# A change to a kernel

A Trainium2 kernel in Tile. Each change is traced through the code before it is run; then its result is given, and at the end why.

## The kernel

This version passes the check below. Parts that the changes do not touch are left out, as marked.

~~~python
import base64
import zlib
from array import array
from contextlib import ExitStack
import concourse.bass as bass
import concourse.tile as tile
from concourse import mybir
from concourse._compat import with_exitstack
from concourse.masks import make_identity
F32 = mybir.dt.float32
F16 = mybir.dt.float16
I32 = mybir.dt.int32
I16 = mybir.dt.int16
U8 = mybir.dt.uint8
AF = mybir.ActivationFunctionType
ALU = mybir.AluOpType
AX = mybir.AxisListType
P = 128
LN_EPS = 1e-5
EPS = 1e-8
NEG = -1e30
LN2 = 0.6931471805599453
PE, DVE, ACT, POOL, DMA = "PE", "DVE", "ACT", "POOL", "DMA"
class Buffer:
    def __init__(self, plan, pool, tag, shape, dtype, bufs, name, bound):
        self.make = lambda: pool.tile(shape, dtype, tag=tag, name=name, bufs=bufs)
        self.ap, self.name = None, name
        self.tag = tag if bound else None
        if bound:
            plan.slots[tag] = bufs
        self.writes, self.reads = [], []
        self.ops = []
    def __call__(self):
        if self.ap is None:
            self.ap = self.make()
        return self.ap
class Plan:
    SLOT, PATIENCE, IN_FLIGHT = 200, 100, 8
    LANDS, TABLE, COOLS, WARMS = 910, 1283, 1500, 3000
    TURNS = 6
    MOVES = ()
    LOOSE = {"mm"}
    PRICE = {PE: 0, DVE: 4, ACT: 2, POOL: 1, DMA: 0}
    LAGS = {
        PE: {PE: 3, DVE: 200, ACT: 200, POOL: 200, DMA: 150},
        DVE: {PE: 176, DVE: 127, ACT: 160, POOL: 155, DMA: 150},
        ACT: {PE: 180, DVE: 110, ACT: 143, POOL: 130, DMA: 150},
        POOL: {PE: 150, DVE: 74, ACT: 61, POOL: 88, DMA: 100},
        DMA: {PE: 35, DVE: 0, ACT: 0, POOL: 0, DMA: 100},
    }
    def __init__(self):
        self.ops, self.slots, self.buffers = [], {}, []
    def buffer(self, pool, tag, shape, dtype, bufs, name, bound=True):
        b = Buffer(self, pool, tag, shape, dtype, bufs, name, bound)
        self.buffers.append(b)
        return b
    def view(self, make, name):
        b = Buffer(self, None, None, None, None, 1, name, False)
        b.make = make
        self.buffers.append(b)
        return b
    def op(self, engine, cost, run, writes, reads, table=None, other=()):
        me = len(self.ops)
        deps = set()
        pair = lambda x: x if isinstance(x, tuple) else (x, None)
        meets = lambda a, b: a is None or b is None or a == b
        for b, part in map(pair, reads):
            deps.update(o for q, o in b.writes if meets(part, q))
            b.reads.append((part, me))
            b.ops.append(me)
        for b, part in map(pair, writes):
            deps.update(o for q, o in b.writes + b.reads if meets(part, q) and o != me)
            b.writes.append((part, me))
            b.ops.append(me)
        tiles = {id(b): b for b, _ in map(pair, [*writes, *reads])}.values()
        self.ops.append(Op([(engine, cost, run), *other], deps, [b for b in tiles if b.tag], table))
        for d in deps:
            self.ops[d].users.append(me)
        return me
# ... lines 80 to 91 left out
        run = Schedule(self)
        open_ops = {}
        def opens(i):
            open_ops[i] = [run.ready(i, way) for way in range(len(ops[i].ways))]
# ... lines 96 to 123 left out
        for _ in ops:
# ... lines 125 to 143 left out
    def replay(self, sequence, ways):
        run = Schedule(self)
        for i in sequence:
            if not run.add(i, ways[i]):
                return None
        return run
    def backward(self, run):
        ops = self.ops
        heirs = {id(run.before[id(b)]): b for b in self.buffers if run.before.get(id(b))}
        top = max(run.ends)
        late = [0] * len(ops)
        busy = {e: [] for e in (PE, DVE, ACT, POOL, DMA, None)}
        def latest(engine, at, cost):
            k = 0
            for k, (begin, end) in enumerate([*busy[engine], (-1e9, -1e9)]):
                if begin >= at:
                    continue
                if end <= at - cost:
                    break
                at = min(at, begin)
            busy[engine].insert(k, (at - cost, at))
            return at - cost
# ... lines 166 to 181 left out
        run = self.forward(weight, bias)
# ... lines 183 to 194 left out
    def order(self):
        run = self.known() or self.new()
        self.plan = run.ways, run.starts, run.ends, run
        return sorted(range(len(self.ops)), key=lambda o: (run.starts[o], o)), run.ways
    def known(self):
        codes = array("H", zlib.decompress(base64.b85decode("".join(ORDER.split()))))
        if len(codes) != len(self.ops):
            return None
        ways = [0] * len(codes)
        for c in codes:
            ways[c >> 2] = c & 3
        return self.replay([c >> 2 for c in codes], ways)
# ... lines 207 to 210 left out
        for turn in range(self.TURNS):
# ... lines 212 to 214 left out
        run, weight = best
# ... lines 216 to 219 left out
    def shake(self, seed, weight, bias):
        def rnd(n):
            nonlocal seed
            seed = (seed * 1103515245 + 12345) & 0x7FFFFFFF
            return (seed >> 8) % n
# ... lines 225 to 234 left out
        for i, w in enumerate(weight):
            if first <= w < first + width:
                if kind < 2:
                    weight[i] += rnd(2 * most + 1) - most
                elif len(bias[i]) > 1:
                    for k in range(len(bias[i])):
                        if rnd(8) == 0:
                            bias[i][k] = rnd(2 * most + 1) - most
class Schedule:
    def __init__(self, plan):
        self.plan = plan
        n = len(plan.ops)
        self.ways, self.begins, self.starts, self.ends = ([None] * n for _ in range(4))
        self.free = dict.fromkeys((PE, DVE, ACT, POOL, DMA), 0)
        self.landing, self.wires, self.table, self.cold = [], 0, None, plan.WARMS
        self.slots = {t: [None] * k for t, k in plan.slots.items()}
        self.todo = {id(b): len(set(b.ops)) for b in plan.buffers}
        self.from_, self.until, self.before = {}, {}, {}
    def vacant(self, tag):
        return sorted(
            (self.until[id(b)] if b else 0, k)
            for k, b in enumerate(self.slots[tag]) if b is None or self.todo[id(b)] == 0
        )
    def ready(self, i, way):
        ops, engine = self.plan.ops, self.plan.ops[i].ways[way][0]
        lags = self.plan.LAGS
        return max(
            (self.ends[d] + lags[ops[d].ways[self.ways[d]][0]][engine] for d in ops[i].deps),
            default=0,
        )
    def may_issue(self):
        n = self.plan.IN_FLIGHT
        return self.landing[-n] if len(self.landing) >= n else 0
    def add(self, i, way):
        plan = self.plan
        o = plan.ops[i]
        engine, cost, _ = o.ways[way]
        at = max(self.free[engine], self.ready(i, way))
        for b in o.tiles:
            if id(b) not in self.from_:
                got = self.vacant(b.tag)
                if not got:
                    return False
                until, k = got[0]
                self.before[id(b)] = self.slots[b.tag][k]
                self.slots[b.tag][k] = b
                self.from_[id(b)] = until + plan.SLOT
            at = max(at, self.from_[id(b)])
        if engine == DMA:
            at = max(at, self.may_issue())
        begin = at
        if engine == DMA:
            self.free[DMA] = at + cost[0]
            self.wires = max(self.wires, self.free[DMA] + cost[1]) + cost[2]
            end = self.wires + plan.LANDS
            self.landing.append(end)
        else:
            if engine == ACT and o.table and o.table != self.table:
                at += plan.TABLE if self.table else 0
                self.table = o.table
            if engine == PE:
                if at - self.free[PE] > plan.COOLS:
                    self.cold = at + plan.WARMS
                if at < self.cold:
                    cost = min(2 * cost, cost + self.cold - at)
            end = self.free[engine] = at + cost
        self.ways[i], self.begins[i], self.starts[i], self.ends[i] = way, begin, at, end
        for b in o.tiles:
            self.todo[id(b)] -= 1
            self.until[id(b)] = max(self.until.get(id(b), 0), end)
        return True
class Op:
    def __init__(self, ways, deps, tiles, table):
        self.ways, self.deps, self.tiles, self.table, self.users = ways, deps, tiles, table, []
ORDER = """
c$@<O00001
"""
BIG, HI = 8, 1
TURNED = ((0, 1, 2, 3), ())
Z_TURNED = (0, 1, 2, 3)
AHEAD = 0
@with_exitstack
def kernel_body(
    ctx: ExitStack,
    tc: tile.TileContext,
    x: bass.AP,
    mem: bass.AP,
    mask: bass.AP,
    w1: bass.AP,
    g1: bass.AP,
# ... lines 325 to 329 left out
):
    nc = tc.nc
    B, S, D = x.shape
    M = mem.shape[1]
    H = w1.shape[0]
    NC = S // P
    ND = D // P
    NH = H // P
    HC = 512
    HW = 1024
    NW = H // HW
    NK = 4
    const = ctx.enter_context(tc.tile_pool(name="const", bufs=1))
    big = ctx.enter_context(tc.tile_pool(name="big", bufs=BIG))
    small = ctx.enter_context(tc.tile_pool(name="small", bufs=6))
    fp = ctx.enter_context(tc.tile_pool(name="fp", bufs=2))
    att = ctx.enter_context(tc.tile_pool(name="att", bufs=2))
    ps_mm = ctx.enter_context(tc.tile_pool(name="ps_mm", bufs=3, space=bass.MemoryType.PSUM))
    ps_o = ctx.enter_context(tc.tile_pool(name="ps_o", bufs=1, space=bass.MemoryType.PSUM))
    ps_a = ctx.enter_context(tc.tile_pool(name="ps_a", bufs=1, space=bass.MemoryType.PSUM))
    V, A, G, T, Q = nc.vector, nc.scalar, nc.gpsimd, nc.tensor, nc.sync
    plan = Plan()
    op = plan.op
    def fixed(name, shape, dtype=F32):
        return plan.buffer(const, name, shape, dtype, 1, name, bound=False)
    def few(name, n, key, dtype=F32, bufs=6):
        return plan.buffer(small, name, [P, n], dtype, bufs, f"{name}_{key}", bound=False)
    def bcast(ap, shape):
        return ap.rearrange("p (n o) -> p n o", o=1).broadcast_to(shape)
    def tiny(run, writes, reads, pool=True):
        op(DVE, 70, lambda: run(V), writes, reads,
           other=[(POOL, 170, lambda: run(G))] if pool else ())
    ident, ident_h = fixed("ident", [P, P]), fixed("ident_h", [P, P], F16)
    mean_w, ones = fixed("mean_w", [P, P]), fixed("ones", [1, P])
    neg_half = fixed("neg_half", [P, NC])
    means = fixed("means", [P, 3])
    alpha = fixed("alpha", [P, 3])
    mask_u8 = fixed("mask_u8", [P, B, M], U8)
    mask_bias = fixed("mask_bias", [P, B, M])
    valid = fixed("valid", [P, B])
    g_bc, g3_bc = fixed("g_bc", [P, 2, D]), fixed("g3_bc", [P, H])
    w1T, w2T = (
        fixed(name, [P, NK, HC // P * ND, P], F16) for name in ("w1T", "w2T"))
    w3T = fixed("w3T", [P, NH, D], F16)
    def constants():
        op(POOL, 400, lambda: make_identity(nc, ident()), [ident], [])
        op(POOL, 3400,
           lambda: G.dma_start(
               mask_u8().rearrange("p b m -> p (b m)"),
               mask.rearrange("b m -> (b m)").partition_broadcast(P)),
           [mask_u8], [])
        op(DVE, 150, lambda: V.memset(mean_w(), 1.0 / (H * D)), [mean_w], [])
        op(DVE, 150, lambda: V.memset(ones(), 1.0), [ones], [])
        op(DVE, 20, lambda: V.memset(neg_half(), -0.5), [neg_half], [])
        op(DVE, 140, lambda: V.tensor_copy(ident_h(), ident()), [ident_h], [ident])
    def masks():
        keep = plan.buffer(att, "t", [P, B, M], F32, 2, "keep")
        op(DVE, 335, lambda: V.tensor_copy(keep(), mask_u8()), [keep], [mask_u8])
        op(DVE, 335,
           lambda: V.tensor_scalar(mask_bias(), keep(), -NEG, NEG, ALU.mult, ALU.add),
           [mask_bias], [keep])
        op(DVE, 602, lambda: V.tensor_reduce(valid(), keep(), AX.X, ALU.max), [valid], [keep])
    def rsqrt(dst, src, n, writes, reads):
        op(POOL, 300 + 165 * n,
           lambda: G.tensor_tensor(dst(), src(), neg_half()[:, :n], ALU.pow),
           writes, [*reads, neg_half])
    def flip(dst, src, dst_of, src_of, n, rows, name, on_pe):
        if not on_pe:
            op(DMA, (1244, 6, 900 * n * rows // 1024),
               lambda: Q.dma_start_transpose(dst_of(), src_of()), [dst], src if isinstance(src, list) else [src])
            return
        pt = plan.buffer(ps_mm, "mm", [P, n, rows], F16, 3, f"pt_{name}")
        def turn():
            for i in range(n):
                T.transpose(
                    pt()[:, i, :], src_of()[:, i * P : (i + 1) * P], ident_h()[:rows, :rows]
                )
        op(PE, 107 * n, turn, [pt], [*(src if isinstance(src, list) else [src]), ident_h])
        op(DVE, 62 + n * rows * 11 // 21, lambda: V.tensor_copy(dst_of(), pt()), [dst], [pt],
           other=[(ACT, 60 + n * rows * 5 // 6, lambda: A.copy(dst_of(), pt()))])
    raw = {}
    def load_w(i):
        w = (w1, w2, w3)[i]
        def load(k):
            t = raw[i, k]
            if i < 2:
                rows = w[k * (H // NK) : (k + 1) * (H // NK), :]
                Q.dma_start(
                    t().rearrange("p (j d) -> p j d", d=D), rows.rearrange("(j p) d -> p j d", p=P)
                )
            else:
                Q.dma_start(t(), w[k * P : (k + 1) * P, :])
        for k in range(NK):
            if i == 1 and k < NK // 2:
                raw[i, k] = plan.view(
                    lambda k=k: w3T()[:, NH // 2 * k : NH // 2 * (k + 1), :]
                    .rearrange("p n d -> p (n d)").bitcast(F32), f"raw_{i}_{k}")
            else:
                raw[i, k] = plan.buffer(big, "big", [P, H], F32, BIG, f"raw_{i}_{k}")
            op(DMA, (475, 650, 2913), lambda k=k: load(k), [raw[i, k]], [])
    stat = {}
    def measure_w(i):
        pieces = [(k, 0, H) for k in range(NK - 1)]
        pieces += [(NK - 1, at, H // 2) for at in (0, H // 2)]
        part = few("part", NK + 1, i)
        before = [raw[1, k] for k in range(NK // 2)] if i == 2 else []
        pm = plan.buffer(ps_o, "o", [P, 1], F32, 1, f"pm_{i}")
        for n, (k, at, width) in enumerate(pieces):
            t = lambda k=k, at=at, width=width: raw[i, k]()[:, at : at + width]
            if i < 2:
                junk, place = lambda k=k: w2T()[:, k, :, :].rearrange("p r t -> p (r t)"), (w2T, k)
            else:
                junk = lambda k=k: w3T()[:, NK * k : NK * (k + 1), :].rearrange("p n d -> p (n d)")
                place = (w3T, (k,))
            op(ACT, 150 + width * 5 // 6,
               lambda n=n, t=t, junk=junk, width=width: A.activation(
                   junk()[:, :width], t(), AF.Abs, accum_out=part()[:, n : n + 1]),
               [(part, n), place, *before], [raw[i, k]],
               other=[(DVE, 68 + width * 25 // 24,
                       lambda n=n, t=t: V.tensor_reduce(
                           part()[:, n : n + 1], t(), AX.X, ALU.add,
                           apply_absolute_value=True))])
            op(PE, 100,
               lambda n=n: T.matmul(
                   pm(), mean_w(), part()[:, n : n + 1],
                   start=(n == 0), stop=(n == len(pieces) - 1)),
               [pm], [mean_w, (part, n)])
            if at == 0:
                yield
        ws = few("ws", 1, i)
        op(DVE, 70, lambda: V.tensor_scalar(ws(), pm(), EPS, None, ALU.add), [ws], [pm])
        op(DVE, 75, lambda: V.reciprocal(ws(), ws()), [ws], [])
        op(DVE, 70, lambda: V.tensor_copy(means()[:, i : i + 1], pm()), [(means, i)], [pm])
        stat[i] = ws
        yield
    def quantise_w(i):
        ws = stat[i]
        for k in range(NK):
            t = raw[i, k]
            q = place = plan.buffer(fp, "hT", [P, H], F16, 3, f"tq_{i}_{k}")
            op(ACT, 1893,
               lambda t=t, q=q: A.activation(
                   q().bitcast(I16), t(), AF.Tanh, scale=ws()),
               [place], [t, ws])
            op(DVE, 602, lambda q=q: V.tensor_copy(q(), q().bitcast(I16)), [place], [],
               other=[(POOL, 1950,
                       lambda q=q: G.tensor_scalar(
                           q(), q().bitcast(I16), 1.0, 0.0, ALU.mult, ALU.add))])
            if i < 2 and k not in TURNED[i]:
                wT = (w1T, w2T)[i]
                op(DMA, (2140, 6, 1800),
                   lambda k=k, q=q, wT=wT: Q.dma_start_transpose(wT()[:, k, :, :], q()),
                   [(wT, k)], [place])
            elif i < 2:
                pt = plan.buffer(ps_mm, "mm", [P, H], F16, 3, f"pw_{i}_{k}")
                def turn(q=q, pt=pt):
                    for n in range(0, H, P):
                        T.transpose(pt()[:, n : n + P], q()[:, n : n + P], ident_h())
                op(PE, 900, turn, [pt], [place, ident_h])
                wT = (w1T, w2T)[i]
                to = lambda k=k, wT=wT: wT()[:, k, :, :].rearrange("p r t -> p (r t)")
                op(DVE, 1131, lambda to=to, pt=pt: V.tensor_copy(to(), pt()), [(wT, k)], [pt],
                   other=[(ACT, 1770, lambda to=to, pt=pt: A.copy(to(), pt()))])
            else:
                op(DMA, (2140, 6, 1800),
                   lambda k=k, q=q: Q.dma_start_transpose(w3T()[:, :, k * P : (k + 1) * P], q()),
                   [(w3T, k), *((w3T, (j,)) for j in range(NK)),
                    *(raw[1, j] for j in range(NK // 2))], [place])
            yield
    def arctanh(first, last):
        w = last - first
        f = few("at_f", 24, first, bufs=2)
# ... lines 502 to 506 left out
        given = [(means, k) for k in range(first, last)]
        def v(run, reads=(), pool=True):
            if pool:
                tiny(run, [f, n], list(reads))
            else:
                op(DVE, 75, lambda: run(V), [f, n], list(reads))
# ... lines 513 to 535 left out
        for k in (13, 11, 9, 7, 5, 3):
            v(lambda e, k=k: e.scalar_tensor_tensor(
                c(SER), c(SER), 1.0 / k, c(U2), ALU.add, ALU.mult), pool=False)
        v(lambda e: e.scalar_tensor_tensor(c(SER), c(SER), 1.0, c(U), ALU.add, ALU.mult), pool=False)
        v(lambda e: e.tensor_tensor(c(SER), c(SER), c(KF), ALU.add))
        v(lambda e: e.scalar_tensor_tensor(c(SER), c(RT), 0.0, c(SER), ALU.mult, ALU.add), pool=False)
        tiny(lambda e: e.tensor_scalar(
                 alpha()[:, first:last], c(SER), 1.0 / 127, 0.0, ALU.mult, ALU.add),
             [(alpha, k) for k in range(first, last)], [f])
    xs, mts, att_state, mem_f = {}, {}, {}, {}
    def load_x(b):
        if b % 2 == 0:
            both = plan.buffer(att, "both", [P, D], F32, 1, f"both_{b}")
            op(DMA, (475, 650, 729),
               lambda: Q.dma_start(both(), mem[b : b + 2].rearrange("b m d -> (b m) d")), [both], [])
            mem_f[b] = mem_f[b + 1] = measure_mem(b, both)
        mt = plan.buffer(att, "mem", [P, D], F32, 2, f"mem_{b}")
        for half in range(2):
            op(DMA, (650, 650, 364),
               lambda half=half: Q.dma_start(mt()[half * M : (half + 1) * M, :], mem[b]),
               [(mt, half)], [])
        xt = plan.buffer(big, "big", [P, NC, D], F32, BIG, f"x_{b}")
        view = x[b].rearrange("(p c) d -> p c d", c=NC)
        n = 2 if b == 0 else NC
        for c in range(0, NC, n):
            op(DMA, (475, 650, 2913 * n // NC),
               lambda c=c: Q.dma_start(xt()[:, c : c + n, :], view[:, c : c + n, :]),
               [(xt, c + i) for i in range(n)], [])
        mts[b], xs[b] = mt, xt
    def measure_mem(b, both):
        f = few("mf", 7, b)
        op(DVE, 602,
           lambda: V.tensor_reduce(
               f()[:, 0:1], both(), AX.X, ALU.max, apply_absolute_value=True), [(f, 0)], [both])
        pr = plan.buffer(ps_a, "a", [1, 2, M], F32, 1, f"pam_{b}")
        op(PE, 110,
           lambda: T.transpose(pr().rearrange("p b m -> p (b m)"), f()[:, 0:1], ident()),
           [pr], [(f, 0), ident])
        tops = few("top", 2, b, bufs=2)
        top = lambda: tops()[0:1, :]
        op(DVE, 198, lambda: V.tensor_reduce(top(), pr(), AX.X, ALU.max), [tops], [pr])
        op(DVE, 70, lambda: V.tensor_scalar(top(), top(), 2e-38, None, ALU.max), [tops], [])
        op(DVE, 70,
           lambda: V.tensor_scalar(
               top().bitcast(I32), top().bitcast(I32), 0x7F800000, None, ALU.bitwise_and),
           [tops], [])
        pe = plan.buffer(ps_a, "a", [P, 2], F32, 1, f"pe_{b}")
        op(PE, 250, lambda: T.matmul(pe(), ones(), top(), start=True, stop=True),
           [pe], [ones, tops])
        op(DVE, 71, lambda: V.reciprocal(f()[:, 1:3], pe()), [(f, 1)], [pe])
        op(DVE, 65,
           lambda: V.tensor_scalar(f()[:, 3:5], pe(), float(D) ** -0.5, None, ALU.mult),
           [(f, 2)], [pe])
        op(DVE, 70,
           lambda: V.tensor_tensor(f()[:, 5:7], pe(), valid()[:, b : b + 2], ALU.mult),
           [(f, 3)], [pe, valid])
        return f
    def split_mem(b):
        mt, f = mts[b], mem_f[b]
        ms = plan.buffer(att, "ms", [P, 2, D], F16, 2, f"ms_{b}")
        mT = plan.buffer(att, "mT", [P, 2 * ND, M], F16, 2, f"mT_{b}")
        inverse = lambda: f()[:, 1 + b % 2 : 2 + b % 2]
# ... lines 598 to 605 left out
        return ms, mT, f
    def pre(b, tiles=range(NC)):
        xt = xs[b]
        n, lo, hi = len(tiles), tiles[0], tiles[-1] + 1
# ... lines 610 to 618 left out
        at = lambda k: mv()[:, (2 + k) * n : (3 + k) * n]
# ... lines 620 to 655 left out
            def score(c=c, xT=xT):
                for k in range(2 * ND):
                    T.matmul(
                        psc()[:, c, :, :].rearrange("p s m -> p (s m)"),
                        xT()[:, k, :],
                        mT().rearrange("p (s d) m -> p d s m", s=2)[:, k % ND, :, :],
                        start=(k == 0), stop=(k == 2 * ND - 1),
                    )
# ... lines 664 to 666 left out
        part, cost = lambda: sc()[:, lo:hi, :], 62 + 67 * n
# ... lines 668 to 675 left out
        top = lambda: mx()[:, lo:hi]
# ... lines 677 to 682 left out
    post_state, x_sum = {}, {}
    def expo(*batches, tiles=range(NC)):
        n, lo, hi = len(tiles), tiles[0], tiles[-1] + 1
        if lo == 0:
# ... lines 687 to 693 left out
        def run():
            for b in batches:
                A.activation(post_state[b][0]()[:, lo:hi, :], att_state[b][4]()[:, lo:hi, :], AF.Exp)
        op(ACT, (97 + 53 * n) * len(batches), run, [(post_state[b][0], lo) for b in batches],
           [(att_state[b][4], lo) for b in batches], table="exp")
        yield
    def post(b, tiles=range(NC)):
        ms, _, f, _, _, mx = att_state[b]
        pr, ph, pT = post_state[b]
        xt, xf = xs[b], x_sum[b]
        n, lo, hi = len(tiles), tiles[0], tiles[-1] + 1
        rs, part = lambda: mx()[:, NC + lo : NC + hi], lambda: pr()[:, lo:hi, :]
# ... lines 706 to 721 left out
        for c in range(lo, hi, 2):
            po = plan.buffer(ps_mm, "mm", [P, 2, D], F32, 3, f"po_{b}_{c}")
            def read(c=c, po=po):
                for i in range(2):
                    for s in range(2):
                        T.matmul(
                            po()[:, i, :], pT()[:, c + i, :], ms()[:, s, :],
                            start=(s == 0), stop=(s == 1),
                        )
# ... lines 731 to 744 left out
    def quantise_x(b):
        xt, xf = xs[b], x_sum[b]
        for tiles in ((0,), (1,), (2, 3)) if b == 0 else ((0, 1), (2, 3)):
            n = len(tiles)
            u = f"{b}_{tiles[0]}"
            ss = few("xss", n, u, bufs=8)
            f = few("zf", 7 * n, u, bufs=8)
            RR, AM, QS, FAC = range(4)
            rr = lambda f=f, n=n: f()[:, 0:n]
            am, qs, fac = (
                lambda k=k, f=f, n=n: f()[:, n + 2 * n * k : 3 * n + 2 * n * k].rearrange(
                    "p (i g) -> p i g", g=2)
                for k in range(3)
            )
            zs = []
            for i, c in enumerate(tiles):
                xm = plan.buffer(fp, "xm", [P, 1, D], F32, 3, f"xm_{b}_{c}")
                minus = lambda c=c: xf()[:, NC + c : NC + c + 1]
                op(POOL, 671,
                   lambda c=c, xm=xm, minus=minus: G.tensor_scalar(
                       xm()[:, 0, :], xt()[:, c, :], 1.0, minus(), ALU.mult, ALU.add),
                   [xm], [(xt, c), (xf, NC + c)],
                   other=[(ACT, 613,
                           lambda c=c, xm=xm, minus=minus: A.activation(
                               xm()[:, 0, :], xt()[:, c, :], AF.Identity, bias=minus())),
                          (DVE, 335,
                           lambda c=c, xm=xm, minus=minus: V.tensor_scalar(
                               xm()[:, 0, :], xt()[:, c, :], 1.0, minus(), ALU.mult, ALU.add))])
                sq = plan.buffer(fp, "sq", [P, HW], F16, 1, f"xsq_{b}_{c}")
                op(ACT, 613,
                   lambda i=i, c=c, minus=minus, sq=sq, ss=ss: A.activation(
# ... lines 776 to 818 left out
            for i, c in enumerate(tiles):
# ... lines 820 to 822 left out
                for g in range(2):
# ... lines 824 to 826 left out
                    by = lambda e, to, from_, by: e.tensor_scalar(
                        to, from_, by, 1.0, ALU.mult, ALU.mult)
                    op(ACT, 613, lambda way=way: by_act(*way()), [(xm, g)], [z, (f, QS)],
                       other=[(POOL, 671, lambda way=way, by=by: by(G, *way())),
                              (DVE, 335, lambda way=way, by=by: by(V, *way()))])
                op(DVE, 335, lambda ints=ints, zq=zq: V.tensor_copy(zq(), ints()), [xm], [],
                   other=[(POOL, 1014,
                           lambda ints=ints, zq=zq: G.tensor_scalar(
                               zq(), ints(), 1.0, 0.0, ALU.mult, ALU.add))])
                zT = plan.buffer(fp, "zT", [P, 2 * ND, P], F16, 5, f"zT_{b}_{c}")
                flip(zT, xm, zT, zq, 2 * ND, P, f"z_{b}_{c}", b == 0 and c in Z_TURNED)
                ready[b, c] = (zT, f, lambda i=i, fac=fac: fac()[:, i, :], late)
                yield
    pending = []
    def start_down():
        b, c, hT, f = pending.pop(0)
        po = plan.buffer(ps_o, "o", [P, D], F32, 1, f"pd_{b}_{c}")
        return b, c, hT, f, po
    def down_quarter(state, q):
        b, c, hT, f, po = state
        def run():
            for n in range(q * NH // 4, (q + 1) * NH // 4):
                T.matmul(
                    po(), hT()[:, n * P : (n + 1) * P], w3T()[:, n, :],
                    start=(n == 0), stop=(n == NH - 1),
                )
        op(PE, 864, run, [po], [(hT, q // 2), w3T])
        if q < 3:
            return
        xt = xs[b]
        op(DVE, 663,
           lambda: V.scalar_tensor_tensor(
               xt()[:, c, :], po(), f()[:, 6:7], xt()[:, c, :], ALU.mult, ALU.add),
           [(xt, c)], [po, (f, 6)])
        view = out[b].rearrange("(p c) d -> p c d", c=NC)
        if b == B - 1:
            op(DMA, (475, 650, 730), lambda: Q.dma_start(view[:, c, :], xt()[:, c, :]), [], [(xt, c)])
        elif c == NC - 1:
            op(DMA, (475, 650, 2913), lambda: Q.dma_start(view, xt()), [], [xt])
    begun = {}
    def linear(b, c, g, j):
        zT = ready[b, c][0]
        ps = plan.buffer(ps_mm, "mm", [P, HW], F32, 3, f"p{g}_{b}_{c}_{j}")
        wT = (w1T, w2T)[g]
        def weight(d, k):
            return wT()[:, k, :, :].rearrange("p (r n) t -> p n r t", n=ND)[:, d, :, :]
        def run():
            for d in range(ND):
                for k in range(HW // HC):
                    T.matmul(
                        ps()[:, k * HC : (k + 1) * HC], zT()[:, g * ND + d, :],
                        weight(d, j * HW // HC + k), start=(d == 0), stop=(d == ND - 1),
                    )
        op(PE, 1730, run, [ps], [zT, (wT, 2 * j), (wT, 2 * j + 1)])
        return ps
    def gate(b, c, j):
        if j == 0:
            begun[b, c] = plan.buffer(big, "big", [P, H], F32, BIG, f"h_{b}_{c}")
        h = begun[b, c]
        _, f, fac, _ = ready[b, c]
        ps = linear(b, c, 0, j)
        op(ACT, 998,
           lambda: A.activation(
               h()[:, j * HW : (j + 1) * HW], ps(), AF.Silu, scale=fac()[:, 0:1]),
           [(h, j)], [ps, (f, (3, 0))], table="silu")
    def up(b, c, between):
        _, factors, fac, late = ready[b, c]
        if late:
            late.pop(0)()
        u = f"{b}_{c}"
        f = few("hf", 7, u, bufs=8)
        col = lambda k: f()[:, k : k + 1]
        ahead = (b, c) in begun
        def combine(j):
            h = begun[b, c]
            cols = lambda: h()[:, j * HW : (j + 1) * HW]
            ps = linear(b, c, 1, j)
            op(DVE, 1196,
               lambda: V.scalar_tensor_tensor(
                   cols(), ps(), fac()[:, 1:2], cols(), ALU.mult, ALU.mult),
               [(h, j)], [ps, (factors, (3, 1))])
            sq = plan.buffer(fp, "sq", [P, HW], F16, 1, f"sq_{u}_{j}")
            op(ACT, 1040,
               lambda: A.activation(
                   sq(), cols(), AF.Square, scale=float(H) ** -0.5, accum_out=col(j)),
               [sq, (f, j)], [(h, j)])
            gain = lambda e: e.tensor_tensor(
                cols(), cols(), g3_bc()[:, j * HW : (j + 1) * HW], ALU.mult)
            op(POOL, 2303, lambda: gain(G), [(h, j)], [g3_bc],
               other=[(DVE, 1135, lambda: gain(V))])
        for j in range(NW):
            if not ahead:
                gate(b, c, j)
            between(2 * j)
            combine(j)
            between(2 * j + 1)
        h = begun[b, c]
        tiny(lambda e: e.scalar_tensor_tensor(col(3), col(0), EPS, col(1), ALU.add, ALU.add),
             [(f, 3)], [(f, 0), (f, 1)], pool=False)
        rsqrt(lambda: col(3), lambda: col(3), 1, [(f, 3)], [])
        op(DVE, 2202,
           lambda: V.tensor_reduce(col(2), h(), AX.X, ALU.max, apply_absolute_value=True),
           [(f, 2)], [h])
        op(DVE, 129, lambda: V.tensor_scalar(col(4), col(2), col(3), 1e-4, ALU.mult, ALU.max),
           [(f, 4)], [(f, 2), (f, 3)])
        op(DVE, 75, lambda: V.reciprocal(col(5), col(4)), [(f, 5)], [(f, 4)])
        op(DVE, 70,
           lambda: V.scalar_tensor_tensor(col(5), col(5), 127.0, col(3), ALU.mult, ALU.mult),
           [(f, 5)], [(f, 3)])
        op(POOL, 150, lambda: G.tensor_tensor(col(6), col(4), alpha()[:, 2:3], ALU.mult),
           [(f, 6)], [(f, 4), (alpha, 2)])
        ints = plan.buffer(fp, "hi", [P, H], I16, HI, f"hi_{u}")
        hq = lambda: ints().bitcast(F16)
        op(ACT, 1893, lambda: A.activation(ints(), h(), AF.Copy, scale=col(5)),
           [ints], [h, (f, 5)],
           other=[(DVE, 1135, lambda: V.tensor_scalar(ints(), h(), col(5), None, ALU.mult))])
        op(DVE, 602, lambda: V.tensor_copy(hq(), ints()), [ints], [],
           other=[(POOL, 1950,
                   lambda: G.tensor_scalar(hq(), ints(), 1.0, 0.0, ALU.mult, ALU.add))])
        hT = plan.buffer(fp, "hT", [P, H], F16, 3, f"hT_{u}")
        for j in range(2):
            op(DMA, (1244, 6, 900),
               lambda j=j: Q.dma_start_transpose(
                   hT()[:, j * H // 2 : (j + 1) * H // 2].rearrange("p (n t) -> p n t", t=P),
                   hq()[:, j * H // 2 : (j + 1) * H // 2]),
               [(hT, j)], [ints])
        pending.append((b, c, hT, f))
    def whole(*steps):
        for s in steps:
            for _ in s:
                pass
    constants()
    masks()
    load_x(0)
    load_w(0)
    for g, src in enumerate((g1, g2)):
        op(DMA, (475, 650, 730), lambda g=g, src=src: Q.dma_start(g_bc()[:, g, :], src.partition_broadcast(P)),
           [(g_bc, g)], [])
    for tiles in (range(0, 2), range(2, 4)):
        whole(pre(0, tiles), expo(0, tiles=tiles), post(0, tiles))
    whole(measure_w(0), quantise_w(0))
    load_w(1)
    op(DMA, (475, 650, 2913), lambda: Q.dma_start(g3_bc(), g3.partition_broadcast(P)), [g3_bc], [])
    arctanh(0, 1)
    whole(quantise_x(0))
# ... lines 972 to 980 left out
    def once(f, *a):
        f(*a)
        yield
    STEPS = {"measure_w": NK + 1, "quantise_w": NK, "pre": 8, "expo": 1, "post": 3, "half": 5, "once": 1}
    jobs = []
    def job(first, last, *gens):
        def chain():
            for g in gens:
                yield from g
        jobs.append([first, last, sum(STEPS[g.__name__] for g in gens), chain()])
# ... lines 991 to 1020 left out
    def half(z):
        for _ in range(5):
            yield next(z, None)
    LAG = 3
    quarters = 0
    for b in range(B):
        during(b)
        for c in range(NC):
            state = start_down() if len(pending) >= LAG else None
            def between(q):
# ... lines 1031 to 1033 left out
                for j in jobs:
                    first, last, left, gen = j
                    if first <= quarters <= last:
                        n = -(-left // (last - quarters + 1))
                        for _ in range(n):
                            next(gen)
                        j[2] -= n
                        if quarters == last:
                            assert next(gen, None) is None
                quarters += 1
            up(b, c, between)
    while pending:
        state = start_down()
        for q in range(4):
            down_quarter(state, q)
    order, ways = plan.order()
    if DEBUG:
        DEBUG(plan)
    with tc.manual_schedule():
        for o in order:
            plan.ops[o].ways[ways[o]][2]()
DEBUG = None
_INS = [
# ... lines 1057 to 1059 left out
_OUTS = [((8, 512, 512), "float32")]
def kernel(**inputs):
# ... lines 1062 to 1068 left out
    for name in _INS:
        a = _np.ascontiguousarray(inputs[name])
        arrays[f"in_{name}_dram"] = a
        args.append(nc.dram_tensor(f"in_{name}_dram", a.shape, _mybir.dt.from_np(a.dtype), kind="ExternalInput").ap())
    for i, (shape, dtype) in enumerate(_OUTS):
        dt = _mybir.dt.from_np(_np.dtype(dtype))
        args.append(nc.dram_tensor(f"out_{i}_dram", shape, dt, kind="ExternalOutput").ap())
# ... lines 1076 to 1080 left out
~~~

## The check

Each version is built for the chip and then run in the instruction-level simulator with its race detector on. The run must end, and the outputs must be finite and agree with the reference within bounds. A version can fail by a data race, a semaphore race, a deadlock, NaN or inf, wrong values, a read of memory that it has not written, or a refusal by the build. The simulator fills memory that was never written with NaN and refuses most reads of bytes that still belong to an earlier tile. Tile gives a tile its slot at its first write; tiles of one tag take their slots in the order in which the code first writes them, while other ready work may be reordered; a deadlock over slots is found when the kernel is built.

## Change 1, to the kernel above

~~~diff
--- before.py
+++ after.py
@@ -35,12 +35,13 @@
             self.ap = self.make()
         return self.ap
 class Plan:
-    SLOT, PATIENCE, IN_FLIGHT = 200, 100, 8
-    LANDS, TABLE, COOLS, WARMS = 910, 1283, 1500, 3000
+    START, SLOT, PATIENCE, IN_FLIGHT = 570, 200, 100, 8
+    LANDS, TABLE = 910, 1283
+    TICK, FULL = 3413, 1310
     TURNS = 6
     MOVES = ()
     LOOSE = {"mm"}
-    PRICE = {PE: 0, DVE: 4, ACT: 2, POOL: 1, DMA: 0}
+    PRICE = {PE: 0, DVE: 1, ACT: 1, POOL: 0, DMA: 0}
     LAGS = {
         PE: {PE: 3, DVE: 200, ACT: 200, POOL: 200, DMA: 150},
         DVE: {PE: 176, DVE: 127, ACT: 160, POOL: 155, DMA: 150},
@@ -245,8 +246,9 @@
         self.plan = plan
         n = len(plan.ops)
         self.ways, self.begins, self.starts, self.ends = ([None] * n for _ in range(4))
-        self.free = dict.fromkeys((PE, DVE, ACT, POOL, DMA), 0)
-        self.landing, self.wires, self.table, self.cold = [], 0, None, plan.WARMS
+        self.free = dict.fromkeys((PE, DVE, ACT, POOL, DMA), plan.START)
+        self.landing, self.wires, self.table = [], 0, None
+        self.tick, self.work, self.slow = 0, 0, True
         self.slots = {t: [None] * k for t, k in plan.slots.items()}
         self.todo = {id(b): len(set(b.ops)) for b in plan.buffers}
         self.from_, self.until, self.before = {}, {}, {}
@@ -265,6 +267,21 @@
     def may_issue(self):
         n = self.plan.IN_FLIGHT
         return self.landing[-n] if len(self.landing) >= n else 0
+    def matmuls(self, at, cost):
+        size = self.plan.TICK
+        while True:
+            tick = at // size
+            if tick != self.tick:
+                self.slow = tick != self.tick + 1 or self.work < self.plan.FULL
+                self.tick, self.work = tick, 0
+            rate = 2 if self.slow else 1
+            room = (tick + 1) * size - at
+            if cost * rate <= room:
+                self.work += cost
+                return at + cost * rate
+            self.work += room // rate
+            cost -= room // rate
+            at += room
     def add(self, i, way):
         plan = self.plan
         o = plan.ops[i]
@@ -292,12 +309,7 @@
             if engine == ACT and o.table and o.table != self.table:
                 at += plan.TABLE if self.table else 0
                 self.table = o.table
-            if engine == PE:
-                if at - self.free[PE] > plan.COOLS:
-                    self.cold = at + plan.WARMS
-                if at < self.cold:
-                    cost = min(2 * cost, cost + self.cold - at)
-            end = self.free[engine] = at + cost
+            end = self.free[engine] = self.matmuls(at, cost) if engine == PE else at + cost
         self.ways[i], self.begins[i], self.starts[i], self.ends[i] = way, begin, at, end
         for b in o.tiles:
             self.todo[id(b)] -= 1
@@ -309,7 +321,8 @@
 ORDER = """
 c$@<O00001
 """
-BIG, HI = 8, 1
+BIG, XM, BOTH = 9, 2, 1
+LAST = 0
 TURNED = ((0, 1, 2, 3), ())
 Z_TURNED = (0, 1, 2, 3)
 AHEAD = 0
@@ -373,16 +386,16 @@
     w3T = fixed("w3T", [P, NH, D], F16)
     def constants():
         op(POOL, 400, lambda: make_identity(nc, ident()), [ident], [])
-        op(POOL, 3400,
-           lambda: G.dma_start(
-               mask_u8().rearrange("p b m -> p (b m)"),
-               mask.rearrange("b m -> (b m)").partition_broadcast(P)),
-           [mask_u8], [])
         op(DVE, 150, lambda: V.memset(mean_w(), 1.0 / (H * D)), [mean_w], [])
         op(DVE, 150, lambda: V.memset(ones(), 1.0), [ones], [])
         op(DVE, 20, lambda: V.memset(neg_half(), -0.5), [neg_half], [])
         op(DVE, 140, lambda: V.tensor_copy(ident_h(), ident()), [ident_h], [ident])
     def masks():
+        op(DMA, (475, 650, 200),
+           lambda: Q.dma_start(
+               mask_u8().rearrange("p b m -> p (b m)"),
+               mask.rearrange("b m -> (b m)").partition_broadcast(P)),
+           [mask_u8], [])
         keep = plan.buffer(att, "t", [P, B, M], F32, 2, "keep")
         op(DVE, 335, lambda: V.tensor_copy(keep(), mask_u8()), [keep], [mask_u8])
         op(DVE, 335,
@@ -404,7 +417,7 @@
                 T.transpose(
                     pt()[:, i, :], src_of()[:, i * P : (i + 1) * P], ident_h()[:rows, :rows]
                 )
-        op(PE, 107 * n, turn, [pt], [*(src if isinstance(src, list) else [src]), ident_h])
+        op(PE, 56 * n * rows // P, turn, [pt], [*(src if isinstance(src, list) else [src]), ident_h])
         op(DVE, 62 + n * rows * 11 // 21, lambda: V.tensor_copy(dst_of(), pt()), [dst], [pt],
            other=[(ACT, 60 + n * rows * 5 // 6, lambda: A.copy(dst_of(), pt()))])
     raw = {}
@@ -433,7 +446,6 @@
         pieces += [(NK - 1, at, H // 2) for at in (0, H // 2)]
         part = few("part", NK + 1, i)
         before = [raw[1, k] for k in range(NK // 2)] if i == 2 else []
-        pm = plan.buffer(ps_o, "o", [P, 1], F32, 1, f"pm_{i}")
         for n, (k, at, width) in enumerate(pieces):
             t = lambda k=k, at=at, width=width: raw[i, k]()[:, at : at + width]
             if i < 2:
@@ -449,17 +461,16 @@
                        lambda n=n, t=t: V.tensor_reduce(
                            part()[:, n : n + 1], t(), AX.X, ALU.add,
                            apply_absolute_value=True))])
-            op(PE, 100,
-               lambda n=n: T.matmul(
-                   pm(), mean_w(), part()[:, n : n + 1],
-                   start=(n == 0), stop=(n == len(pieces) - 1)),
-               [pm], [mean_w, (part, n)])
             if at == 0:
                 yield
+        pm = plan.buffer(ps_o, "o", [P, NK + 1], F32, 1, f"pm_{i}")
+        op(PE, 100, lambda: T.matmul(pm(), mean_w(), part(), start=True, stop=True),
+           [pm], [mean_w, part])
+        mean = lambda: means()[:, i : i + 1]
+        op(DVE, 70, lambda: V.tensor_reduce(mean(), pm(), AX.X, ALU.add), [(means, i)], [pm])
         ws = few("ws", 1, i)
-        op(DVE, 70, lambda: V.tensor_scalar(ws(), pm(), EPS, None, ALU.add), [ws], [pm])
+        tiny(lambda e: e.tensor_scalar(ws(), mean(), EPS, 1.0, ALU.add, ALU.mult), [ws], [(means, i)])
         op(DVE, 75, lambda: V.reciprocal(ws(), ws()), [ws], [])
-        op(DVE, 70, lambda: V.tensor_copy(means()[:, i : i + 1], pm()), [(means, i)], [pm])
         stat[i] = ws
         yield
     def quantise_w(i):
@@ -545,7 +556,7 @@
     xs, mts, att_state, mem_f = {}, {}, {}, {}
     def load_x(b):
         if b % 2 == 0:
-            both = plan.buffer(att, "both", [P, D], F32, 1, f"both_{b}")
+            both = plan.buffer(att, "both", [P, D], F32, BOTH, f"both_{b}")
             op(DMA, (475, 650, 729),
                lambda: Q.dma_start(both(), mem[b : b + 2].rearrange("b m d -> (b m) d")), [both], [])
             mem_f[b] = mem_f[b + 1] = measure_mem(b, both)
@@ -580,7 +591,7 @@
                top().bitcast(I32), top().bitcast(I32), 0x7F800000, None, ALU.bitwise_and),
            [tops], [])
         pe = plan.buffer(ps_a, "a", [P, 2], F32, 1, f"pe_{b}")
-        op(PE, 250, lambda: T.matmul(pe(), ones(), top(), start=True, stop=True),
+        op(PE, 110, lambda: T.matmul(pe(), ones(), top(), start=True, stop=True),
            [pe], [ones, tops])
         op(DVE, 71, lambda: V.reciprocal(f()[:, 1:3], pe()), [(f, 1)], [pe])
         op(DVE, 65,
@@ -758,7 +769,7 @@
             )
             zs = []
             for i, c in enumerate(tiles):
-                xm = plan.buffer(fp, "xm", [P, 1, D], F32, 3, f"xm_{b}_{c}")
+                xm = plan.buffer(fp, "xm", [P, 1, D], F32, XM, f"xm_{b}_{c}")
                 minus = lambda c=c: xf()[:, NC + c : NC + c + 1]
                 op(POOL, 671,
                    lambda c=c, xm=xm, minus=minus: G.tensor_scalar(
@@ -838,9 +849,12 @@
                 ready[b, c] = (zT, f, lambda i=i, fac=fac: fac()[:, i, :], late)
                 yield
     pending = []
-    def start_down():
+    n_short = [0]
+    SHORT = [(B - 1, c) for c in range(NC)][NC - LAST :]
+    def start_down(last=False):
         b, c, hT, f = pending.pop(0)
-        po = plan.buffer(ps_o, "o", [P, D], F32, 1, f"pd_{b}_{c}")
+        pool, tag, bufs = (ps_mm, "mm", 3) if last else (ps_o, "o", 1)
+        po = plan.buffer(pool, tag, [P, D], F32, bufs, f"pd_{b}_{c}")
         return b, c, hT, f, po
     def down_quarter(state, q):
         b, c, hT, f, po = state
@@ -863,6 +877,28 @@
             op(DMA, (475, 650, 730), lambda: Q.dma_start(view[:, c, :], xt()[:, c, :]), [], [(xt, c)])
         elif c == NC - 1:
             op(DMA, (475, 650, 2913), lambda: Q.dma_start(view, xt()), [], [xt])
+    def down_last(state):
+        b, c, hT, f, po = state
+        xt = xs[b]
+        view = out[b].rearrange("(p c) d -> p c d", c=NC)
+        for j in range(2):
+            cols = slice(j * D // 2, (j + 1) * D // 2)
+            def run(q, cols=cols):
+                for n in range(q * NH // 2, (q + 1) * NH // 2):
+                    T.matmul(
+                        po()[:, cols], hT()[:, n * P : (n + 1) * P], w3T()[:, n, cols],
+                        start=(n == 0), stop=(n == NH - 1),
+                    )
+            for q in range(2):
+                op(PE, 874, lambda q=q, run=run: run(q), [(po, j)],
+                   [(hT, q), w3T, *([(po, 0)] if j else [])])
+            op(DVE, 396,
+               lambda cols=cols: V.scalar_tensor_tensor(
+                   xt()[:, c, cols], po()[:, cols], f()[:, 6:7], xt()[:, c, cols],
+                   ALU.mult, ALU.add),
+               [(xt, (c, j))], [(xt, c), (po, j), (f, 6)])
+            op(DMA, (475, 650, 400), lambda cols=cols: Q.dma_start(view[:, c, cols], xt()[:, c, cols]),
+               [], [(xt, (c, j))])
     begun = {}
     def linear(b, c, g, j):
         zT = ready[b, c][0]
@@ -894,9 +930,16 @@
         if late:
             late.pop(0)()
         u = f"{b}_{c}"
-        f = few("hf", 7, u, bufs=8)
+        f = few("hf", 8, u, bufs=8)
         col = lambda k: f()[:, k : k + 1]
         ahead = (b, c) in begun
+        halves = (b, c) in SHORT
+        def largest(j):
+            op(DVE, 1135,
+               lambda: V.tensor_reduce(
+                   col(7 - 5 * j), begun[b, c]()[:, j * HW : (j + 1) * HW], AX.X, ALU.max,
+                   apply_absolute_value=True),
+               [(f, 7 - 5 * j)], [(begun[b, c], j)])
         def combine(j):
             h = begun[b, c]
             cols = lambda: h()[:, j * HW : (j + 1) * HW]
@@ -914,6 +957,8 @@
                 cols(), cols(), g3_bc()[:, j * HW : (j + 1) * HW], ALU.mult)
             op(POOL, 2303, lambda: gain(G), [(h, j)], [g3_bc],
                other=[(DVE, 1135, lambda: gain(V))])
+            if halves:
+                largest(j)
         for j in range(NW):
             if not ahead:
                 gate(b, c, j)
@@ -924,9 +969,13 @@
         tiny(lambda e: e.scalar_tensor_tensor(col(3), col(0), EPS, col(1), ALU.add, ALU.add),
              [(f, 3)], [(f, 0), (f, 1)], pool=False)
         rsqrt(lambda: col(3), lambda: col(3), 1, [(f, 3)], [])
-        op(DVE, 2202,
-           lambda: V.tensor_reduce(col(2), h(), AX.X, ALU.max, apply_absolute_value=True),
-           [(f, 2)], [h])
+        if halves:
+            tiny(lambda e: e.tensor_tensor(col(2), col(2), col(7), ALU.max),
+                 [(f, 2)], [(f, 7)])
+        else:
+            op(DVE, 2202,
+               lambda: V.tensor_reduce(col(2), h(), AX.X, ALU.max, apply_absolute_value=True),
+               [(f, 2)], [h])
         op(DVE, 129, lambda: V.tensor_scalar(col(4), col(2), col(3), 1e-4, ALU.mult, ALU.max),
            [(f, 4)], [(f, 2), (f, 3)])
         op(DVE, 75, lambda: V.reciprocal(col(5), col(4)), [(f, 5)], [(f, 4)])
@@ -935,29 +984,45 @@
            [(f, 5)], [(f, 3)])
         op(POOL, 150, lambda: G.tensor_tensor(col(6), col(4), alpha()[:, 2:3], ALU.mult),
            [(f, 6)], [(f, 4), (alpha, 2)])
-        ints = plan.buffer(fp, "hi", [P, H], I16, HI, f"hi_{u}")
+        hT = plan.buffer(fp, "hT", [P, H], F16, 3, f"hT_{u}")
+        if halves:
+            for j in range(2):
+                place = (w1T, n_short[0] + j)
+                q = lambda k=place[1]: w1T()[:, k, : HW // P, :].rearrange("p r t -> p (r t)")
+                ints = lambda q=q: q().bitcast(I16)
+                from_ = lambda j=j: h()[:, j * HW : (j + 1) * HW]
+                op(ACT, 1003,
+                   lambda ints=ints, from_=from_: A.activation(
+                       ints(), from_(), AF.Copy, scale=col(5)), [place], [(h, j), (f, 5)],
+                   other=[(DVE, 602,
+                           lambda ints=ints, from_=from_: V.tensor_scalar(
+                               ints(), from_(), col(5), 1.0, ALU.mult, ALU.mult))])
+                op(DVE, 335, lambda q=q, ints=ints: V.tensor_copy(q(), ints()), [place], [])
+                flip((hT, j), [place], lambda j=j: hT()[:, j * HW : (j + 1) * HW].rearrange(
+                    "p (n t) -> p n t", t=P), q, HW // P, P, f"h_{u}_{j}", True)
+            n_short[0] += 2
+            pending.append((b, c, hT, f))
+            return
+        ints = lambda: h().bitcast(I16)[:, :H]
         hq = lambda: ints().bitcast(F16)
-        op(ACT, 1893, lambda: A.activation(ints(), h(), AF.Copy, scale=col(5)),
-           [ints], [h, (f, 5)],
-           other=[(DVE, 1135, lambda: V.tensor_scalar(ints(), h(), col(5), None, ALU.mult))])
-        op(DVE, 602, lambda: V.tensor_copy(hq(), ints()), [ints], [],
+        op(ACT, 1893, lambda: A.activation(ints(), h(), AF.Copy, scale=col(5)), [h], [(f, 5)])
+        op(DVE, 602, lambda: V.tensor_copy(hq(), ints()), [h], [],
            other=[(POOL, 1950,
                    lambda: G.tensor_scalar(hq(), ints(), 1.0, 0.0, ALU.mult, ALU.add))])
-        hT = plan.buffer(fp, "hT", [P, H], F16, 3, f"hT_{u}")
         for j in range(2):
             op(DMA, (1244, 6, 900),
                lambda j=j: Q.dma_start_transpose(
                    hT()[:, j * H // 2 : (j + 1) * H // 2].rearrange("p (n t) -> p n t", t=P),
                    hq()[:, j * H // 2 : (j + 1) * H // 2]),
-               [(hT, j)], [ints])
+               [(hT, j)], [h])
         pending.append((b, c, hT, f))
     def whole(*steps):
         for s in steps:
             for _ in s:
                 pass
     constants()
+    load_x(0)
     masks()
-    load_x(0)
     load_w(0)
     for g, src in enumerate((g1, g2)):
         op(DMA, (475, 650, 730), lambda g=g, src=src: Q.dma_start(g_bc()[:, g, :], src.partition_broadcast(P)),
@@ -1043,9 +1108,12 @@
                 quarters += 1
             up(b, c, between)
     while pending:
-        state = start_down()
-        for q in range(4):
-            down_quarter(state, q)
+        state = start_down(True)
+        if pending:
+            for q in range(4):
+                down_quarter(state, q)
+        else:
+            down_last(state)
     order, ways = plan.order()
     if DEBUG:
         DEBUG(plan)
~~~

### Trace

1. The hunks in the diff's order.
 - `Plan` constants: `START`, `TICK`, `FULL` and `PRICE` change the cost model only.
 - `Schedule.__init__`, `matmuls`, `add`: PE timing model; no tile.
 - `BIG` 8 to 9, `XM` 2, `BOTH` 1, `LAST = 0`; `HI` removed.
 - `constants`/`masks`: the `mask_u8` load moves from a `G.dma_start` in `constants` to a `Q.dma_start` in `masks`.
 - `flip`: only the cost changes.
 - `measure_w`: one matmul over `part` into `pm` [P, 5], tag "o"; `means` by `tensor_reduce`; `ws` from `means`.
 - `load_x`, `measure_mem`, `quantise_x`: `BOTH`, a cost, `XM`.
 - `start_down(last)`: `po` from "mm" or "o"; new `SHORT`, `n_short`.
 - `down_last`: column halves of `po`, `xt` and `out`.
 - `up`: `hf` gets 8 columns; `largest`; a `halves` branch that uses `w1T`; `ints` now lies inside `h`.
 - Driver: `load_x(0)` now comes before `masks()`; the tail uses `start_down(True)` and `down_last`.

2. Timing model. `matmuls` loops while `cost * rate > room`, with `room = (tick + 1) * size - at`, which is at least 1. With room 1 and rate 2, `room // rate` is 0, but `at += room` still advances to the next tick, so the loop ends. `self.cold` is gone, and its printed uses are all removed. Times only select an order and each op's way, while `deps` bounds which orders are legal. The closing line is `at += room`.

3. Space. "big" grows by one tile of 2048 × 4 = 8192 bytes. "hi" gives back 2048 × 2 = 4096 and "xm" gives back 512 × 4 = 2048. The net growth is 2048 bytes per partition, and `hf` adds 4 bytes per buffer before padding. The total cannot be formed, because lines with further tiles are left out. In PSUM, "mm" is 3 × 4096 bytes = 6 banks, "o" is 1 and "a" is 1, giving 8. A [P, 512] F32 `po` on "mm" fits its 4096-byte slot.

4. `measure_w`. `pieces` for NK = 4 is (0,0,2048), (1,0,2048), (2,0,2048), (3,0,1024), (3,1024,1024), so n runs 0 to 4 and fills all five columns of `part`. The matmul reads `part` with part None, which meets every `(part, n)` write, so all five come first. Yields are four at `at == 0` plus the last, 5 in all, matching `STEPS["measure_w"] = NK + 1`. Summing five column means gives what five accumulating matmuls gave. `V.tensor_reduce(mean(), pm(), ...)` has one PSUM input, which is legal. The Pool way of `ws` reads `mean()` in SBUF, so it touches no PSUM. This hunk holds.

5. Mask load. `mask_u8` is U8, and the DMA moves to `Q`. The Trainium skill's page on DMA allows casts only from GpSimd. The dtype of `mask` comes from the array passed to `kernel`, so a cast cannot be decided here. The other operands are a plain broadcast like that of `g3_bc`. Is every reader of the mask chain placed after it? The driver hunk decides that.

6. Driver order. The new code is:
 `constants()`
 `load_x(0)`
 `masks()`
 What does `load_x(0)` create? With b = 0, `b % 2 == 0` holds and it executes `mem_f[b] = mem_f[b + 1] = measure_mem(b, both)`. `measure_mem` is an ordinary function that ends in `return f` and has no `yield`, so all its ops are recorded immediately. Among them:
 `V.tensor_tensor(f()[:, 5:7], pe(), valid()[:, b : b + 2], ALU.mult)`, writes `[(f, 3)]`, reads `[pe, valid]`.
 Who writes `valid`? The only printed writer is in `masks`: `V.tensor_reduce(valid(), keep(), AX.X, ALU.max), [valid], [keep]`. `constants` writes `ident`, `mean_w`, `ones`, `neg_half` and `ident_h`, but not `valid`.

7. Could the planner restore the order? `Plan.op` collects read dependencies as `deps.update(o for q, o in b.writes if meets(part, q))`. When the `measure_mem` op is recorded, `valid.writes` is empty, so it gets no edge from any writer. It also executes `b.reads.append((part, me))`. When `masks()` records the reduction, `deps.update(o for q, o in b.writes + b.reads ...)` includes the earlier read. The edge therefore points from the multiply to the writer: the reduction must come after the multiply. `Schedule.ready` takes `self.ends[d]` for each dep, so the writer cannot be placed first. Final emission sorts by start and calls each op under `tc.manual_schedule()`, so the multiply is emitted before anything has written `valid`.

8. Could another first write cover those bytes? `valid` is `fixed("valid", [P, B])` in `const`, with its own tag. Columns 0:2 are read for b = 0. No memset targets it. For b = 2 and later, `load_x` is presumably recorded after `masks()`, and there the edge is right. Batches 0 and 1 alone take the bad read, on every schedule.

9. `ints` inside `h`. `h` is [P, 2048] F32; its I16 view is 4096 wide and `[:, :H]` takes bytes 0 to 4095. Element i is written at byte 2i and read at 4i, so an ascending stream on ACT writes behind its reads. The DVE way, which could enter a two-port mode and overtake its reads, was dropped. The transposes read [h], part None. No fault found.

10. `SHORT`. `[NC - 0 :]` is `[4:]` of a four-element list, hence empty. `halves` is always False, and `largest` and the `w1T` branch never run.

11. `down_last`. Half 0 closes with `stop` at n = NH - 1 before half 1 issues `start`, and the edge `(po, 0)` holds that order. The Trainium skill's PSUM page says that start clears bits and not data, so half 0's sums survive. The DVE read of half 0 shares a bank with the PE writes of half 1; the framework's bank tracking orders two engines on one bank of one tensor. The `xt` writes carry `(c, j)` and also read `(xt, c)`, so they follow earlier writes of that column. The output DMAs read the same `(c, j)` names. This holds.

12. Weighing. One certain fault remains: the multiply in `measure_mem(0)` reads `valid` before its only writer, and the dependency edge even forces that order. It is met near the start, before the changes in `up` and the tail matter. The possible mask cast is undecided and ranks below it. The forecast is a read of memory never written, with a build complaint about the unwritten tile or a NaN as the less likely label.

Verdict before the run: it reads memory that it has not written, or goes out of bounds (chance of passing: 3 in 100).

### Result

The version read memory that it had not written, or went out of bounds.

~~~text
RuntimeError: Attempt to read data for sbuf tensor valid_121 (id: 20) accessed memory that's uninitialized
~~~

## Trying a fix

Steps 6 to 8 found this fault: `valid_121` (id 20) is the `valid` tile, read through `measure_mem` before its writer. A repair must record `masks()` before `load_x(0)`; restoring the two driver lines supplies that edge, and the queue change for `mask_u8` stays.

~~~diff
--- before.py
+++ after.py
@@ -1022,6 +1022,6 @@
                 pass
     constants()
+    masks()
     load_x(0)
-    masks()
     load_w(0)
     for g, src in enumerate((g1, g2)):
~~~

The reduction into `valid` is now recorded first, so the multiply depends on it and no schedule can reverse them. The printed reads of `ident` and `ones` already follow `constants`. The earlier run reached the simulator, so space and the mask load on `Q` passed the build. The order is planned anew, and `ints` inside `h`, two `xm` slots and `down_last` may hide a later fault; that risk looks small. Chance of passing: 85 in 100.

The patched version passed the check.

The run confirms that the read of `valid` now follows its writer; `down_last` and `ints` inside `h` passed with the rest, none tested alone, and nothing ran on a chip. The patch cures the fault. It gives up recording the loads of `load_x(0)` ahead of the mask load. "A repair must record `masks()` before `load_x(0)`" is too strong: recording only `measure_mem` after `masks()` would do.

## Why change 1 failed

The rule comes from `Plan.op`: a read gets edges only to writes already in `b.writes`, and a later write depends on that read. Before the change, calling `masks()` ahead of `load_x(0)` protected the multiply.

A chip would be harmed too: the multiply would take whatever bytes SBUF held as the validity factor for batches 0 and 1. The use of columns 5 and 6 of `f` is left out, so the output error cannot be told.

The trace in hindsight. Steps 6 and 7 decided it: the recording order and the reversed edge both hold, and the run bore them out. Step 5's doubt was on the dtype of `mask`; the patched version keeps that load on `Q`, so the check accepts it. Step 8's "presumably" for later batches rested on left-out lines. With `LAST = 0`, `halves` is always False, so the pass says nothing of that branch.

To carry over. When calls are reordered in a kernel that derives dependencies from recording order, list every buffer that a call moved earlier reads, or that a call moved later writes, through its helpers too, and check that its writer is still recorded before its reader; a late writer becomes a successor of the read.
